# A change to a kernel

A Trainium2 kernel in raw Bass. Each change is traced through the code before it is run; then its result is given, and at the end why.

## The inputs

From the reference program:

~~~python
kernel_name = 'mk_decoder_preln_d1_seqx_r8_90e990'
~~~

The reference program's inputs, by name, type and shape:

~~~text
x: float32 [1, 1024, 128]
ctx_1024: float32 [1, 6404, 128]
L0_attn_down_w: float32 [128, 64]
L0_attn_down_b: float32 [64]
L0_attn_up_w: float32 [64, 128]
L0_attn_up_b: float32 [128]
L0_attn_norm1_w: float32 [64]
L0_attn_norm2_w: float32 [128]
L0_attn_qkv1_w: float32 [32, 96]
L0_attn_qkv1_b: float32 [96]
L0_attn_proj1_w: float32 [32, 32]
L0_attn_proj1_b: float32 [32]
L0_attn_rpb1: float32 [19, 8]
L0_attn_qkv2_w: float32 [32, 96]
L0_attn_qkv2_b: float32 [96]
L0_attn_proj2_w: float32 [32, 32]
L0_attn_proj2_b: float32 [32]
L0_attn_rpb2: float32 [39, 8]
L0_attn_ffn_w1: float32 [128, 256]
L0_attn_ffn_b1: float32 [256]
L0_attn_ffn_w2: float32 [256, 128]
L0_attn_ffn_b2: float32 [128]
L0_xattn_Wq: float32 [128, 128]
L0_ffn_router_w: float32 [128, 8]
L0_ffn_router_b: float32 [8]
L0_ffn_sw1: float32 [128, 256]
L0_ffn_sb1: float32 [256]
L0_ffn_sw2: float32 [256, 128]
L0_ffn_sb2: float32 [128]
L0_ffn_rw1: float32 [8, 128, 256]
L0_ffn_rb1: float32 [8, 256]
L0_ffn_rw2: float32 [8, 256, 128]
L0_ffn_rb2: float32 [8, 128]
~~~

## The kernel

This version passes the check below. Parts that the changes do not touch are left out, as marked.

~~~python
from contextlib import ExitStack
import concourse.bass as bass
from concourse import mybir
F32 = mybir.dt.float32
F32R = mybir.dt.float32r
BF16 = mybir.dt.bfloat16
ALU = mybir.AluOpType
ACT = mybir.ActivationFunctionType
AX = mybir.AxisListType
P = 128
T = 1024
D = 128
NT = T // P
HALVES = 2
TH = NT // HALVES
CH = T // HALVES
DI = 64
C = DI // 2
HD = 4
HID = 256
NC = HID // P
E = 8
EX = E + 1
QKV = 3 * C
DEEP = 3
MASKED = -(2.0 ** 100)
BRANCHES = (dict(w=10, groups=2, windows=(52, 51)), dict(w=20, groups=4, windows=(27, 25)))
# ... lines 28 to 34 left out
FRONT = -(-max(_b["windows"][0] * _b["w"] - _b["shift"] for _b in BRANCHES) // P)
PARTS = (slice(0, FRONT), slice(FRONT, NT))
BIAS_AT = (BRANCHES[1]["w"] * BRANCHES[1]["nh"] * BRANCHES[1]["w"], 0)
BIAS_SEL = BIAS_AT[0] + BRANCHES[0]["w"] * BRANCHES[0]["nh"] * BRANCHES[0]["w"]
BIAS_COLS = BIAS_SEL + 2 * P
BIAS_LOW, BIAS_MASK, BIAS_ROWS = 32, 64, 65
XCOLS = 640
MARGIN = BRANCHES[1]["shift"]
V_N2, V_B1, V_UPB, V_PB, V_N1, V_EB1 = 0, 1, 3, 4, 5, 7
NV = V_EB1 + EX * NC
R_DB, R_B2, R_RB = 0, DI, DI + D
NR = R_RB + E
K_ROWS = 0
K_COLS = K_ROWS + NR
NK = K_COLS + NV
L_FOLD = 0
L_CAUSAL = L_FOLD + 96
L_ROUTER = L_CAUSAL + P
L_TRI = L_ROUTER + E
L_FFN1 = L_TRI + E * E
L_FFN2 = L_FFN1 + HID
NL = L_FFN2 + HID
def spread(ap, axis, n):
    ap = ap.unsqueeze(axis)
    shape = list(ap.shape)
    shape[axis] = n
    return ap.broadcast_to(shape)
def decoder_layer(nc, x, ctx, first, consts, proj_up, up_w, qkv_w, bias, late, moe_w1, moe_w2,
                  moe_b2, out):
    with ExitStack() as stack:
        def sb(name, shape, dt=F32):
            return stack.enter_context(nc.sbuf_tensor(name, shape, dt))
        def sem(name):
            return stack.enter_context(nc.semaphore(name))
        ps = stack.enter_context(nc.psum_tensor("ps", [P, 8, 512], F32))
        x_sb = sb("x_sb", [P, NT, D])
        first_sb = sb("first_sb", [P, DI + P + P])
        down_sb, ident = first_sb[:, 0:DI + P], first_sb[:, DI + P:DI + 2 * P]
# ... lines 73 to 94 left out
        minus_half = sb("minus_half", [P, NT])
# ... lines 96 to 99 left out
        mv = sb("mv", [P, NT, 2])
        rstd0 = sb("rstd0", [P, NT])
        xn = sb("xn", [P, NT, D])
        xs = sb("xs", [P, NT, D])
        xi = sb("xi", [P, NT, DI])
        xi2 = sb("xi2", [P, NT, DI])
        ss = sb("ss", [P, NT])
        rstd1 = sb("rstd1", [P, NT])
        qkv = [[sb(f"qkv{b['w']}_{h}", [P, 3 * HD, b["w"], b["nh"]]) for h in range(2)] for b in BRANCHES]
        prod = [sb(f"prod{b['w']}", [P, HD + 1, n]) for b, n in zip(BRANCHES, elems)]
        half_ident = sb("half_ident", [P, P])
        sc = [prod[b][:, HD, :] for b in range(2)]
        stat = [sb(f"stat{b['w']}", [P, 2, b["w"] * b["nh"]]) for b in BRANCHES]
# ... lines 113 to 117 left out
        ss2 = [sb(f"ss2_{h}", [P, TH]) for h in range(2)]
        rstd2 = [sb(f"rstd2_{h}", [P, TH]) for h in range(2)]
# ... lines 120 to 125 left out
        mv2 = [sb(f"mv2_{h}", [P, TH, 2]) for h in range(2)]
        rstd3 = [sb(f"rstd3_{h}", [P, TH]) for h in range(2)]
# ... lines 128 to 138 left out
        mv3 = sb("mv3", [P, NT, 2])
        rstd4 = sb("rstd4", [P, NT])
# ... lines 141 to 149 left out
        xT_sb = acc[:].rearrange("p t d -> p (t d)")
# ... lines 151 to 157 left out
        with ExitStack() as early:
            hT, sq = [None] * HALVES, [None] * HALVES
            for h in range(HALVES):
                hT[h] = early.enter_context(nc.sbuf_tensor(f"hT_{h}", [P, CH], F32))
                sq[h] = early.enter_context(nc.sbuf_tensor(f"sq_{h}", [P, TH, D], F32))
        xf_hi, xf_lo = [None] * HALVES, [None] * HALVES
        for h in range(HALVES):
            xf_hi[h] = sb(f"xf_hi_{h}", [P, CH], F32R)
            xf_lo[h] = sb(f"xf_lo_{h}", [P, CH], F32R)
        ld_down = sem("ld_down")
        ld_x = [sem("ld_x_0"), sem("ld_x_1")]
        ld_vec = sem("ld_vec")
        ld_proj = sem("ld_proj")
        ld_ctx = sem("ld_ctx")
        ld_qkvw = sem("ld_qkvw")
        ld_bias = sem("ld_bias")
        ld_late = sem("ld_late")
        ld_w1 = sem("ld_w1")
# ... lines 176 to 182 left out
        w1_high_ready = sem("w1_high_ready")
        w1_low_ready = sem("w1_low_ready")
        xf_high_ready = sem("xf_high_ready")
        xf_low_ready = sem("xf_low_ready")
        bias_high = sem("bias_high")
        bias_ready = sem("bias_ready")
        xT_ps = sem("xT_ps")
        wqc_ps = sem("wqc_ps")
        wqc_ready = sem("wqc_ready")
        xT_ready = sem("xT_ready")
        setup_ps = sem("setup_ps")
        downc_ready = sem("downc_ready")
        pu_ready = sem("pu_ready")
        out_bias_ready = sem("out_bias_ready")
        stats0 = sem("stats0")
        rstd0_ready = sem("rstd0_ready")
        xi_ps = sem("xi_ps")
        xi_taken = sem("xi_taken")
        ss_ready = sem("ss_ready")
        rstd1_ready = sem("rstd1_ready")
# ... lines 203 to 210 left out
        qk_ps = [sem("qk10_ps"), sem("qk20_ps")]
# ... lines 212 to 226 left out
        ss2_ready = sem("ss2_ready")
        rstd2_ready = sem("rstd2_ready")
# ... lines 229 to 236 left out
        rstd3_ready = sem("rstd3_ready")
# ... lines 238 to 254 left out
        rstd4_ready = sem("rstd4_ready")
# ... lines 256 to 270 left out
        def qkv_bank(b, h):
            return 4 * h + 1 - b
        def window_sum(b, h):
            if b == 0:
                return ps[:, 4 * h + 1:4 * h + 2, 0:400]
            return ps[:, 4 * h + 2:4 * h + 4, 0:400]
        def window_out(b, h):
            return ps[:, 4 * h + 1 - b, 0:(HD + 1) * BRANCHES[b]["w"] * BRANCHES[b]["nh"]]
        def qk_parts(h):
            return HD if h == 0 else 2
        W1_CUTS = 3
        SLOTS = EX + 1
        BIAS_SLOT = 3
        def slot(h, e):
            return h * SLOTS + e + (e >= BIAS_SLOT)
        def slot_bank(n):
            return 2 + n % 2
        XF_PARTS = ((0, 3), (3, 4))
        def halved(b, h):
            return b == 1 or h == 1
        def bank(h, n):
            return 4 * h + n
        def pT_parts(t):
            if t < 4:
                return [("act" if t % 2 else "dve", 0, t + 1)]
            return [("dve", 0, 4), ("act", 4, t + 1)]
        def pT_bank(t, n):
            return 2 if t < TH else 4 if t % 2 == 0 else 5 if (t, n) == (7, 1) else 6
        def value_cols(t):
            return ps[:, bank(t // TH, 3), 0:D]
        def xf_place(t):
            return (4 * (t // TH), t % TH) if t % TH < 3 else (2 if t < TH else 6, 0)
        def pT_count(t, engine):
            return sum(e == engine for u in range(t + 1) for e, _, _ in pT_parts(u))
        def score_at(t, a):
            if t < TH:
                return (t % 2) * 512
            if t % 2 == 0:
                return (4 + a) * 512
            return 6 * 512 if a == 0 else 6 * 512 - P * (t - 3)
        def score_cols(t):
            n = P * (t + 1)
            at = min(score_at(t, a) for a in range(t // 4 + 1))
            return ps[:].rearrange("p b n -> p (b n)")[:, at:at + n]
        def key_at(t, k):
            if t < TH or t % 2 == 0:
                return k * P
            return (k - 4) * P if k >= 4 else (k + t - 3) * P
        def parts_before(t):
            return sum(len(pT_parts(u)) for u in range(t))
        @block.sync
        def _(sp):
            for n, part in enumerate(PARTS):
                sp.dma_start(x_sb[:, part, :], x[:, part, :]).then_inc(ld_x[n], 16)
            sp.dma_start(consts_sb[:], consts).then_inc(ld_vec, 16)
            sp.dma_start(ctx_sb, ctx).then_inc(ld_ctx, 16)
            sp.dma_start(bias_sb, bias).then_inc(ld_bias, 16)
            sp.dma_start(moe_w1_sb[:], moe_w1).then_inc(ld_w1, 16)
            sp.dma_start(late_sb[:], late).then_inc(ld_late, 16)
            sp.dma_start(moe_w2_sb[:], moe_w2).then_inc(ld_moe, 16)
            sp.dma_start(moe_b2_sb[:], moe_b2).then_inc(ld_moe, 16)
            out_v = out.rearrange("o (t p) d -> (o p) t d", p=P)
            for h in range(HALVES):
                for t in range(TH):
                    sp.wait_ge(moe_taken, slot(h, EX - 1) * TH + t + 1)
                    sp.dma_start(out_v[:, h * TH + t, :], acc[:, h * TH + t, :]).then_inc(stored, 16)
            sp.wait_ge(stored, 16 * NT)
        @block.gpsimd
        def _(pool):
            steps = [0]
            def step(ins):
                steps[0] += 1
                ins.then_inc(pool_step, 1)
            def settle():
                pool.wait_ge(pool_step, steps[0])
            step(pool.memset(minus_half[:], -0.5))
            pool.memset(pu[0][:], 0.0).then_inc(cleared, 1)
            pool.memset(pu[1][:], 0.0).then_inc(cleared, 1)
            settle()
            def rstd(dst, src, scale, eps, ready):
                step(pool.tensor_scalar(dst, src, scale, eps, ALU.mult, ALU.add))
                settle()
                pool.tensor_tensor(dst, dst, minus_half[:, 0:dst.shape[1]], ALU.pow).then_inc(ready, 1)
            def rstd0_pow(n):
                pool.wait_ge(stats0, PARTS[n].stop)
                rstd(rstd0[:, PARTS[n]], mv[:, PARTS[n], 1], 1.0, 1e-5, rstd0_ready)
            def xs_begin():
                pool.wait_ge(ld_vec, 16)
                for n in range(2):
                    pool.wait_ge(ld_x[n], 16)
                step(pool.tensor_tensor(xs[:], x_sb[:], spread(rows_sb[:, R_B2:R_B2 + D], 1, NT), ALU.add))
            def xn_tiles():
                pool.wait_ge(rstd0_ready, 2)
                for t in range(NT):
                    pool.tensor_scalar(xn[:, t, :], x_sb[:, t, :], mv[:, t, 0:1], rstd0[:, t:t + 1],
                                       ALU.subtract, ALU.mult).then_inc(xn_ready, 1)
            def rstd1_pow(n):
                pool.wait_ge(ss_ready, n + 1)
                rstd(rstd1[:, PARTS[n]], ss[:, PARTS[n]], 1.0 / DI, 1e-6, rstd1_ready)
            def w1_low(a):
                pool.wait_ge(w1_high_ready, 1)
                n = EX // W1_CUTS
                e = slice(a * n, (a + 1) * n)
                pool.tensor_tensor(w1_lo[:, e], moe_w1_sb[:, e], w1_hi[:, e].bitcast(F32),
                                   ALU.subtract).then_inc(w1_low_ready, 1)
            def clear():
                pool.memset(ox[1][:], 0.0).then_inc(cleared, 1)
                pool.memset(ox[0][:], 0.0).then_inc(cleared, 1)
                for h in range(HALVES):
                    pool.memset(wts[h][:], 1.0).then_inc(cleared, 1)
            def narrow():
                pool.wait_ge(ld_down, 16)
                pool.tensor_copy(ident16[:], ident).then_inc(casts, 1)
                pool.wait_ge(ld_late, 16)
                pool.tensor_copy(causal16[:], causal_sb).then_inc(casts, 1)
            def rstd2_pow(h):
                pool.wait_ge(ss2_ready, TH * (h + 1))
                rstd(rstd2[h][:], ss2[h][:], 1.0 / D, 1e-6, rstd2_ready)
            def xs_add(h):
                hs = slice(h * TH, (h + 1) * TH)
                pool.wait_ge(xp_ready, h + 1)
                if h == 0:
                    settle()
                pool.tensor_tensor(xs[:, hs, :], xs[:, hs, :], xp[h][:], ALU.add).then_inc(xs_ready, 1)
            def rstd3_pow(h):
                pool.wait_ge(stats2, TH * (h + 1))
                rstd(rstd3[h][:], mv2[h][:, :, 1], 1.0, 1e-5, rstd3_ready)
            def rstd4_pow(t):
                pool.wait_ge(stats3, t + 1)
                rstd(rstd4[:, t:t + 1], mv3[:, t, 1:2], 1.0, 1e-5, rstd4_ready)
            rstd0_pow(0)
            xs_begin()
            rstd0_pow(1)
            rstd1_pow(0)
            rstd1_pow(1)
            clear()
            w1_low(0)
            w1_low(1)
            narrow()
            xn_tiles()
            w1_low(2)
            xs_add(0)
            rstd2_pow(0)
            rstd3_pow(0)
            xs_add(1)
            rstd2_pow(1)
            rstd4_pow(0)
            rstd4_pow(1)
            rstd4_pow(2)
# ... lines 420 to 425 left out
        def window_part(b, h):
            a, z = BRANCHES[b]["first"]
            cut = BRANCHES[b]["windows"][0] * BRANCHES[b]["w"] - a
            src = ps[0:C, 2 + 2 * b:4 + 2 * b, :].rearrange("p a n -> p (a n)")
            if h == 0:
                return winT[b][0:C, a:a + cut], src[:, 0:cut]
            return winT[b][0:C, XCOLS + z + cut:XCOLS + z + T], src[:, cut:T]
        @block.scalar
        def _(act):
            act.dma_start(first_sb[:], first).then_inc(ld_down, 16)
            act.dma_start(qkvw_sb[:], qkv_w).then_inc(ld_qkvw, 16)
            act.dma_start(proj_up_sb[:], proj_up).then_inc(ld_proj, 16)
            act.dma_start(upb_sb[:], up_w).then_inc(ld_proj, 16)
            def downc_copy():
                act.wait_ge(setup_ps, 1)
                act.activation(downc[:], ps[:, 7, 0:DI], ACT.Copy).then_inc(downc_ready, 1)
            def wqc_copy():
                act.wait_ge(wqc_ps, 1)
                act.activation(wqc, ps[:, 7, DI:DI + P], ACT.Copy).then_inc(wqc_ready, 1)
            def xT_copy(a):
                act.wait_ge(xT_ps, a + 1)
                act.activation(xT_sb[:, a * 512:(a + 1) * 512], ps[:, 2 + a, :], ACT.Copy).then_inc(xT_ready, 1)
            def half_copy():
                act.wait_ge(ld_down, 16)
                act.activation(half_ident[:], ident, ACT.Copy, scale=0.5).then_inc(half_ready, 1)
            def bias_split():
                act.wait_ge(ld_bias, 16)
                act.activation(bias_parts[:], bias_sb, ACT.Copy).then_inc(bias_high, 1)
            def window_cols(b, h):
                act.wait_ge(win_ps[b], h + 1)
                act.wait_ge(win_clear, 4)
                act.wait_ge(ld_vec, 16)
                dst, src = window_part(b, h)
                act.activation(dst, src, ACT.Copy, scale=cols_sb[0:C, V_N1 + b:V_N1 + b + 1]).then_inc(win_ready[b], 1)
            def qkv_copy(b, h):
                br = BRANCHES[b]
                act.wait_ge(qkv_ps[b], h + 1)
                src = ps[:, qkv_bank(b, h), 0:br["w"] * br["cols"]]
                src = src.rearrange("p (i c h) -> p c i h", i=br["w"], c=3 * HD)
                act.activation(qkv[b][h][:], src, ACT.Copy).then_inc(qkv_act[b], 1)
            def k_copy():
                act.wait_ge(k_ps, 1)
                act.activation(kT[:].rearrange("p (a n) -> p a n", a=2), ps[:, 6:8, :], ACT.Copy).then_inc(k_ready, 1)
            def g_copy():
                act.wait_ge(g_ps, 1)
                act.activation(gT[:].rearrange("p (a n) -> p a n", a=2), ps[:, 6:8, :], ACT.Copy,
                               scale=float(D) ** -0.5).then_inc(g_ready, 1)
            def w1_high():
                act.wait_ge(ld_w1, 16)
                act.activation(w1_hi[:], moe_w1_sb[:], ACT.Copy).then_inc(w1_high_ready, 1)
            def pu_copy():
                act.wait_ge(setup_ps, 2)
                act.wait_ge(cleared, 2)
                for b in range(2):
                    for g in range(4):
                        r = slice(32 * g, 32 * g + 32)
                        act.activation(pu[b][r, g, :], ps[r, 0, 128 * b:128 + 128 * b], ACT.Copy).then_inc(pu_ready, 1)
                act.activation(out_bias[:], ps[:, 0, 256:257], ACT.Identity,
                               bias=cols_sb[:, V_UPB:V_UPB + 1]).then_inc(out_bias_ready, 1)
            def v_copy():
                act.wait_ge(v_ps, 1)
                act.activation(v_sb[:].rearrange("p (a t) d -> p a (t d)", a=2), ps[:, 6:8, :],
                               ACT.Copy).then_inc(v_ready, 1)
            def window_exp(b, h):
                act.wait_ge(sc_ready[b], h + 1)
                act.activation(sc[b], sc[b], ACT.Exp).then_inc(exp_ready[b], 1)
            def ox_copy(b, h):
                br = BRANCHES[b]
                w, n = br["w"], br["nh"] * HD
                act.wait_ge(vn_ready[b], h + 1)
                act.wait_ge(cleared, 4)
                if h:
                    act.wait_ge(ot_ps[b], h)
                for g in range(br["groups"]):
                    r = slice(g * br["slots"], (g + 1) * br["slots"])
                    act.activation(ox[b][r, 0:w, g * n:(g + 1) * n], vn[b][r].rearrange("p (i c) -> p i c", c=n),
                                   ACT.Copy).then_inc(ox_ready[b], 1)
            def ot_copy(b, h):
                act.wait_ge(ot_ps[b], h + 1)
                if h:
                    act.wait_ge(xc_ps[b], h)
                act.activation(ot[b][:], ps[:, bank(h, 1 - b), 0:ot[b].shape[1]], ACT.Copy).then_inc(ot_ready[b], 1)
            def xc20_copy(h):
                br = BRANCHES[1]
                act.wait_ge(xc_ps[1], h + 1)
                n = br["windows"][h]
                at = MARGIN - br["first"][h]
                for a in range(2):
                    src = ps[:, bank(h, 2 + a), :].rearrange("p (i c s) -> p i c s", i=2, s=br["slots"])
                    src = src[:, :, 0:br["chunks"], 0:n]
                    dst = xcT[:, at:at + n * br["w"]].rearrange("p (s c i) -> p i c s", c=br["chunks"], i=4)
                    act.activation(dst[:, 2 * a:2 * a + 2], src, ACT.Identity,
                                   bias=out_bias[:, 0:1]).then_inc(xc20_ready, 1)
            def xp_squares(h):
                act.wait_ge(xp_ready, h + 1)
                for t in range(TH):
                    act.activation(sq[h][:, t, :], xp[h][:, t, :], ACT.Square,
                                   accum_out=ss2[h][:, t:t + 1]).then_inc(ss2_ready, 1)
            def hT_copy(h):
                act.wait_ge(hT_ps, h + 1)
                act.activation(hT[h][:], ps[:, bank(h, 3), :], ACT.Copy,
                               scale=cols_sb[:, V_N2:V_N2 + 1]).then_inc(hT_ready, 1)
            def ffn_gelu(h, c):
                act.wait_ge(ffn_h_ps, h * NC + c + 1)
                act.activation(ffn_hid[h][:, c, :], ps[:, bank(h, c), :], ACT.Gelu,
                               bias=cols_sb[:, V_B1 + c:V_B1 + c + 1]).then_inc(ffn_h_ready, 1)
            def x1T_copy(h):
                act.wait_ge(x1T_ps, h + 1)
                act.activation(x1T[h][:], ps[:, bank(h, 3), :], ACT.Copy).then_inc(x1T_ready, 1)
            def softmax(t):
                h = t // TH
                act.wait_ge(max_ready, t + 1)
                if t >= 2:
                    act.wait_ge(pT_ps, parts_before(t - 1))
                n = P * (t + 1)
                act.activation(pr[:, t % 2, 0:n], score_cols(t), ACT.Exp, bias=nmx[:, t:t + 1],
                               scale=rstd3[h][:, t % TH:t % TH + 1],
                               accum_out=den[:, t:t + 1]).then_inc(p_ready, 1)
            def pT_copy(t):
                for n, (engine, a, z) in enumerate(pT_parts(t)):
                    if engine == "act":
                        act.wait_ge(pT_ps, parts_before(t) + n + 1)
                        if t >= 2:
                            act.wait_ge(pv_ps, t - 1)
                        else:
                            act.wait_ge(qkv_ps[1], HALVES)
                        act.activation(prT[:, t % 2, a * P:z * P], ps[:, pT_bank(t, n), 0:(z - a) * P],
                                       ACT.Copy).then_inc(pT_act, 1)
            def xfT_copy(h, n):
                a, z = XF_PARTS[n]
                act.wait_ge(xfT_ps, h * TH + z)
                at, k = xf_place(h * TH + a)
                act.activation(xfT[h][:, a * P:z * P], ps[:, at, k * P:(k + z - a) * P],
                               ACT.Copy).then_inc(xfT_ready, 1)
            def xf_high(h, n):
                a, z = XF_PARTS[n]
                act.wait_ge(xfT_ps, h * TH + z)
                act.wait_ge(ffn_ps, h + 1)
                at, k = xf_place(h * TH + a)
                act.activation(xf_hi[h][:, a * P:z * P], ps[:, at, k * P:(k + z - a) * P],
                               ACT.Copy).then_inc(xf_high_ready, 1)
            def router_exp(h):
                act.wait_ge(lg_ready, h + 1)
                act.activation(lg[h][:], lg[h][:], ACT.Exp).then_inc(lexp_ready, 1)
            def wT_copy(h):
                act.wait_ge(wT_ps, h + 1)
                act.activation(wT[h][:], ps[0:EX, slot_bank(h * SLOTS + BIAS_SLOT), :], ACT.Copy).then_inc(wT_ready, 1)
            def moe_gelu(h, e, c):
                k = h * EX + e
                act.wait_ge(moe_h_ps, k * NC + c + 1)
                if k >= DEEP:
                    act.wait_ge(moe_ps, k - DEEP + 1)
                else:
                    act.wait_ge(qkv_ps[0], HALVES)
                i = V_EB1 + e * NC + c
                act.activation(hid[:, k % DEEP, c, :], ps[:, c, :], ACT.Gelu,
                               bias=cols_sb[:, i:i + 1]).then_inc(moe_h_ready, 1)
            half_copy()
            downc_copy()
            xT_copy(0)
            xT_copy(1)
            wqc_copy()
            bias_split()
            k_copy()
            window_cols(0, 0)
            qkv_copy(1, 0)
            window_cols(0, 1)
# ... lines 593 to 687 left out
        def _(dve):
            steps = [0]
            def step(ins):
                steps[0] += 1
                ins.then_inc(dve_step, 1)
            def settle():
                dve.wait_ge(dve_step, steps[0])
            def win_margins(b):
                a, z = BRANCHES[b]["first"]
                cut = BRANCHES[b]["windows"][0] * BRANCHES[b]["w"] - a
                dve.memset(winT[b][0:C, 0:a], 0.0)
                dve.memset(winT[b][0:C, a + cut:XCOLS + z + cut], 0.0)
                dve.memset(winT[b][0:C, XCOLS + z + T:2 * XCOLS], 0.0).then_inc(win_clear, 1)
                dve.memset(winT[b][C:C + 1, :], 1.0).then_inc(win_clear, 1)
            def x_moments(n):
                part = PARTS[n]
                dve.wait_ge(ld_x[n], 16)
                for t in range(part.start, part.stop):
                    step(dve.bn_stats(st[:, t, :], x_sb[:, t, :]))
                settle()
                for t in range(part.start, part.stop):
                    dve.bn_aggr(mv[:, t, :], st[:, t, :]).then_inc(stats0, 1)
            def xi_squares(n):
                part = PARTS[n]
                tiles = part.stop - part.start
                dve.wait_ge(rstd0_ready, n + 1)
                dve.wait_ge(xi_ps, n + 1)
                dve.wait_ge(ld_vec, 16)
                dve.tensor_tensor(xi[:, part, :], ps[:, 1 - n, 0:tiles * DI].rearrange("p (t n) -> p t n", t=tiles),
                                  spread(rstd0[:, part], 2, DI), ALU.mult).then_inc(xi_taken, 1)
                dve.wait_ge(xi_taken, n + 1)
                step(dve.tensor_tensor(xi[:, part, :], xi[:, part, :], spread(rows_sb[:, R_DB:R_DB + DI], 1, tiles),
                                       ALU.add))
                settle()
                step(dve.tensor_tensor(xi2[:, part, :], xi[:, part, :], xi[:, part, :], ALU.mult))
                settle()
                dve.tensor_reduce(ss[:, part], xi2[:, part, :], AX.X, ALU.add).then_inc(ss_ready, 1)
            def xi_norm(n):
                part = PARTS[n]
                dve.wait_ge(ss_ready, n + 1)
                dve.wait_ge(rstd1_ready, n + 1)
                dve.tensor_tensor(xi2[:, part, :], xi[:, part, :], spread(rstd1[:, part], 2, DI),
                                  ALU.mult).then_inc(xin_ready, 1)
            def window_cols20():
                dve.wait_ge(win_clear, 4)
                dve.wait_ge(win_ps[1], 1)
                dst, src = window_part(1, 0)
                dve.tensor_scalar(dst, src, cols_sb[0:C, V_N1 + 1:V_N1 + 2], None, ALU.mult).then_inc(win_ready[1], 1)
            def bias_low():
                dve.wait_ge(bias_high, 1)
                low = slice(BIAS_LOW, BIAS_MASK)
                dve.tensor_tensor(bias_parts[low, 0:BIAS_SEL], bias_sb[low, 0:BIAS_SEL],
                                  bias_parts[low, 0:BIAS_SEL].bitcast(F32), ALU.subtract).then_inc(bias_ready, 1)
            SHAPE = "p (j i h) -> p j i h"
# ... lines 742 to 755 left out
            def window_pairs(b, h):
                settle()
                dve.tensor_tensor(prod[b][:, 0:2, :], prod[b][:, 0:2, :], prod[b][:, 2:4, :],
                                  ALU.add).then_inc(qk_ready[b], 1)
            def window_scores(b, h):
                w = BRANCHES[b]["w"]
                dve.wait_ge(qk_ps[b], h + 1)
                scores = window_sum(b, h).rearrange("p a (j r) -> p a j r", j=w // (b + 1))
                rows4 = sc[b].rearrange("p (a j r) -> p a j r", a=b + 1, j=w // (b + 1))
                top = stat[b][:, 0, :]
                step(dve.tensor_reduce(top, scores.rearrange("p a j r -> p r a j"), AX.XY, ALU.max))
                settle()
                dve.tensor_tensor(rows4, scores, spread(spread(top, 1, w // (b + 1)), 1, b + 1),
                                  ALU.subtract).then_inc(sc_ready[b], 1)
            def window_weighted(b, h, d):
                br = BRANCHES[b]
                w, nh = br["w"], br["nh"]
                if d == 0:
                    dve.wait_ge(exp_ready[b], h + 1)
                v = qkv[b][h][:, 2 * HD + d]
                dve.tensor_tensor(prod[b][:, d, :].rearrange(SHAPE, i=w, h=nh), sc[b].rearrange(SHAPE, i=w, h=nh),
                                  spread(v, 2, w), ALU.mult).then_inc(wv_ready[b], 1)
            def value_add(b, h):
                dve.wait_ge(wv_ready[b], HD * (h + 1))
                n = elems[b] // 2
                dve.tensor_tensor(prod[b][:, :, 0:n], prod[b][:, :, 0:n], prod[b][:, :, n:2 * n],
                                  ALU.add).then_inc(va_ready[b], 1)
            def window_values(b, h):
                br = BRANCHES[b]
                w, nh = br["w"], br["nh"]
                dve.wait_ge(wv_ps[b], h + 1)
                values = window_out(b, h).rearrange("p (d r) -> p d r", d=HD + 1)
                step(dve.reciprocal(stat[b][:, 1, :], values[:, HD, :]))
                settle()
                if h:
                    dve.wait_ge(ox_ready[b], br["groups"] * h)
                dve.tensor_tensor(vn[b][:].rearrange("p (r d) -> p d r", d=HD), values[:, 0:HD],
                                  spread(stat[b][:, 1, :], 1, HD), ALU.mult).then_inc(vn_ready[b], 1)
# ... lines 794 to 807 left out
            def xp_add(h):
                hs = slice(h * TH, (h + 1) * TH)
                dve.wait_ge(xc_tok_ps, h + 1)
                dve.wait_ge(xn_ready, TH * (h + 1))
                dve.tensor_tensor(xp[h][:], ps[:, bank(h, 2), :].rearrange("p (t d) -> p t d", t=TH), xn[:, hs, :],
                                  ALU.add).then_inc(xp_ready, 1)
            def xp_norm(h):
                dve.wait_ge(rstd2_ready, h + 1)
                dve.tensor_tensor(sq[h][:], xp[h][:], spread(rstd2[h][:], 2, D), ALU.mult).then_inc(h_ready, 1)
            def moments(src, h, stats):
                for t in range(TH):
                    step(dve.bn_stats(st2[h][:, t, :], src[:, t, :]))
                settle()
                for t in range(TH):
                    dve.bn_aggr(mv2[h][:, t, :], st2[h][:, t, :]).then_inc(stats, 1)
            def x1_moments(h):
                dve.wait_ge(ffn_ps, h + 1)
                dve.wait_ge(xs_ready, h + 1)
                dve.tensor_tensor(x1[h][:], ps[:, bank(h, 2), :].rearrange("p (t d) -> p t d", t=TH),
                                  xs[:, h * TH:(h + 1) * TH, :], ALU.add).then_inc(x1_ready, 1)
                dve.wait_ge(x1_ready, h + 1)
                moments(x1[h], h, stats2)
            def row_max(t):
                h = t // TH
                dve.wait_ge(s_ps, t + 1)
                step(dve.tensor_reduce(nmx[:, t:t + 1], score_cols(t), AX.X, ALU.max, negate=True))
                settle()
                dve.wait_ge(rstd3_ready, h + 1)
                dve.tensor_tensor(nmx[:, t:t + 1], nmx[:, t:t + 1], rstd3[h][:, t % TH:t % TH + 1],
                                  ALU.mult).then_inc(max_ready, 1)
            def pT_copy(t):
                for n, (engine, a, z) in enumerate(pT_parts(t)):
                    if engine == "dve":
                        dve.wait_ge(pT_ps, parts_before(t) + n + 1)
                        if t >= 2:
                            dve.wait_ge(pv_ps, t - 1)
                        else:
                            dve.wait_ge(qkv_ps[1], HALVES)
                        dve.tensor_copy(prT[:, t % 2, a * P:z * P],
                                        ps[:, pT_bank(t, n), 0:(z - a) * P]).then_inc(pT_dve, 1)
            def x2_tile(t):
                h = t // TH
                dve.wait_ge(p_ready, t + 1)
                step(dve.reciprocal(rden[:, t:t + 1], den[:, t:t + 1]))
                settle()
                dve.wait_ge(pv_ps, t + 1)
                dve.scalar_tensor_tensor(x2[h][:, t % TH, :], value_cols(t), rden[:, t:t + 1],
                                         x1[h][:, t % TH, :], ALU.mult, ALU.add).then_inc(x2_ready, 1)
            def x2_moments(t):
                h = t // TH
                dve.wait_ge(x2_ready, t + 1)
                step(dve.bn_stats(st2[h][:, t % TH, :], x2[h][:, t % TH, :]))
                settle()
                dve.bn_aggr(mv3[:, t, :], st2[h][:, t % TH, :]).then_inc(stats3, 1)
            def x2_norm(t):
                h = t // TH
                dve.wait_ge(stats3, t + 1)
                dve.wait_ge(rstd4_ready, t + 1)
                dve.tensor_scalar(xl[h][:, t % TH, :], x2[h][:, t % TH, :], mv3[:, t, 0:1], rstd4[:, t:t + 1],
                                  ALU.subtract, ALU.mult).then_inc(xf_ready, 1)
            def xf_low(h, n):
                a, z = XF_PARTS[n]
                dve.wait_ge(xf_high_ready, 2 * h + n + 1)
                dve.wait_ge(xfT_ready, 2 * h + n + 1)
                dve.tensor_tensor(xf_lo[h][:, a * P:z * P], xfT[h][:, a * P:z * P],
                                  xf_hi[h][:, a * P:z * P].bitcast(F32), ALU.subtract).then_inc(xf_low_ready, 1)
            def router_logits(h):
                dve.wait_ge(lg_ps, h + 1)
                logits = ps[:, bank(h, 3), 0:TH * E].rearrange("p (t e) -> p t e", t=TH)
                step(dve.tensor_tensor(lg[h][:], logits, spread(rows_sb[:, R_RB:R_RB + E], 1, TH), ALU.add))
                settle()
                step(dve.tensor_reduce(lmx[h][:], lg[h][:], AX.X, ALU.max))
                settle()
                dve.tensor_tensor(lg[h][:], lg[h][:], spread(lmx[h][:], 2, E), ALU.subtract).then_inc(lg_ready, 1)
# ... lines 882 to 901 left out
            def shared_add(h):
                dve.wait_ge(xf_ready, TH * (h + 1))
                dve.wait_ge(x2_ready, TH * (h + 1))
                dve.wait_ge(moe_ps, h * EX + 1)
                dve.tensor_tensor(x2[h], ps[:, slot_bank(slot(h, 0)), :].rearrange("p (t d) -> p t d", t=TH), x2[h],
                                  ALU.add).then_inc(moe_taken, TH)
            def bias_add(h):
                n = h * SLOTS + BIAS_SLOT
                dve.wait_ge(b2_ps, h + 1)
                dve.wait_ge(moe_taken, n * TH)
                dve.tensor_tensor(x2[h], ps[:, slot_bank(n), :].rearrange("p (t d) -> p t d", t=TH), x2[h],
                                  ALU.add).then_inc(moe_taken, TH)
            def moe_add(h, e):
                n = slot(h, e)
                if e == 1:
                    dve.wait_ge(wts_ready, h + 1)
                dve.wait_ge(moe_taken, n * TH)
                dve.wait_ge(moe_ps, h * EX + e + 1)
                for t in range(TH):
                    g = h * TH + t
                    dve.scalar_tensor_tensor(acc[:, g, :], ps[:, slot_bank(n), t * D:(t + 1) * D], wts[h][:, t, e:e + 1],
                                             acc[:, g, :], ALU.mult, ALU.add).then_inc(moe_taken, 1)
            win_margins(1)
            win_margins(0)
            x_moments(0)
            x_moments(1)
            xi_squares(0)
            xi_squares(1)
            xi_norm(0)
            window_cols20()
            bias_low()
# ... lines 933 to 1053 left out
        def _(pe):
            def mm(dst, lhs, rhs, start=True, stop=True):
                return pe.matmul(dst, lhs, rhs, start=start, stop=stop)
            def idle_columns(n):
                pe.wait_ge(cleared, 1)
                zeros = pu[0][:].rearrange("p i d -> p (i d)")
                for _ in range(n):
                    mm(ps[:, 6, :], zeros[:, 0:P], zeros)
            def centre():
                pe.wait_ge(ld_down, 16)
                mm(ps[:, 7, 0:DI], down_sb[:, DI:DI + P], down_sb[:, 0:DI]).then_inc(setup_ps, 1)
            def query_centre():
                pe.wait_ge(ld_down, 16)
                pe.wait_ge(ld_ctx, 16)
                pe.wait_ge(downc_ready, 1)
                mm(ps[:, 7, DI:DI + P], wqT_sb, down_sb[:, DI:DI + P]).then_inc(wqc_ps, 1)
            def x_columns(a):
                pe.wait_ge(ld_down, 16)
                pe.wait_ge(ld_x[a], 16)
                for t in range(4 * a, 4 * a + 4):
                    last = pe.transpose(ps[:, 2 + a, (t % 4) * P:(t % 4 + 1) * P], x_sb[:, t, :], ident)
                last.then_inc(xT_ps, 1)
            def xi_rows(n):
                pe.wait_ge(xT_ready, 2)
                pe.wait_ge(downc_ready, 1)
                for t in range(PARTS[n].start, PARTS[n].stop):
                    at = (t - PARTS[n].start) * DI
                    last = mm(ps[:, 1 - n, at:at + DI], xT_sb[:, t * P:(t + 1) * P], downc[:])
                last.then_inc(xi_ps, 1)
            def keys(a):
                pe.wait_ge(ld_ctx, 16)
                pe.wait_ge(downc_ready, 1)
                pe.wait_ge(wqc_ready, 1)
                last = mm(ps[:, 6 + a, :], wqT_sb, ctxT_sb[:, a * 512:(a + 1) * 512])
                if a == 1:
                    last.then_inc(k_ps, 1)
            def channels(b, n):
                pe.wait_ge(xin_ready, n + 1)
                if n:
                    pe.wait_ge(win_ready[b], 1)
                for t in range(PARTS[n].start, PARTS[n].stop):
                    last = pe.transpose(ps[0:C, 2 + 2 * b + t // 4, (t % 4) * P:(t % 4 + 1) * P],
                                        xi2[:, t, b * C:(b + 1) * C], ident)
                last.then_inc(win_ps[b], 1)
# ... lines 1098 to 1116 left out
            def scores_side(a):
                pe.wait_ge(k_ready, 1)
                last = mm(ps[:, 6 + a, :], wqc, kT[:, a * 512:(a + 1) * 512])
                if a == 1:
                    last.then_inc(g_ps, 1)
            def proj_up():
                pe.wait_ge(ld_proj, 32)
                pe.wait_ge(ld_vec, 16)
                pe.wait_ge(qkv_act[1], 1)
                for b in range(2):
                    mm(ps[:, 0, 128 * b:128 + 128 * b], projT_sb[:, b, :], up_sb[:, b, :])
                mm(ps[:, 0, 256:257], upb_sb[:], cols_sb[0:DI, V_PB:V_PB + 1]).then_inc(setup_ps, 1)
            def qk_sum(b, h, n):
                banks = window_sum(b, h)
# ... lines 1131 to 1167 left out
            def v_rows():
                pe.wait_ge(g_ready, 1)
                for t in range(NT):
                    last = pe.transpose(ps[:, 6 + t // 4, (t % 4) * P:(t % 4 + 1) * P], kT[:, t * P:(t + 1) * P], ident)
                last.then_inc(v_ps, 1)
            def out_columns(b, h):
                br = BRANCHES[b]
                pe.wait_ge(ox_ready[b], br["groups"] * (h + 1))
                if h == 0:
                    pe.wait_ge(ld_late, 16)
                s = br["slots"]
                fold_ap = fold_sb[:, 0:64] if b == 0 else fold_sb[:, 64:96]
                for c in range(br["chunks"]):
                    last = mm(ps[:, bank(h, 1 - b), c * s:(c + 1) * s],
                              ox[b][:, 4 * c:4 * c + 4, :].rearrange("p i c -> p (i c)"), fold_ap)
                last.then_inc(ot_ps[b], 1)
            def out_project(b, h):
                br = BRANCHES[b]
                s, n = br["slots"], br["chunks"]
                pe.wait_ge(ot_ready[b], h + 1)
                if b == 0:
                    pe.wait_ge(ot_ready[1], h + 1)
                at = bank(h, 2 * b)
                for i in range(4):
                    cols = (n if i < 2 or br["w"] % 4 == 0 else n - 1) * s
                    last = mm(ps[:, at + i // 2, (i % 2) * 256:(i % 2) * 256 + cols], pu[b][:, i, :], ot[b][:, 0:cols])
                last.then_inc(xc_ps[b], 1)
            def to_tokens(h):
                pe.wait_ge(xc_ready, 4 * (h + 1))
                pe.wait_ge(xc20_ready, 2 * (h + 1))
                for t in range(TH):
                    at = MARGIN + (h * TH + t) * P
                    last = pe.transpose(ps[:, bank(h, 2), t * P:(t + 1) * P], xcT[:, at:at + P], ident)
                last.then_inc(xc_tok_ps, 1)
            def h_columns(h):
                pe.wait_ge(h_ready, h + 1)
                for t in range(TH):
                    last = pe.transpose(ps[:, bank(h, 3), t * P:(t + 1) * P], sq[h][:, t, :], ident)
                last.then_inc(hT_ps, 1)
            def ffn_hidden(h, c):
                pe.wait_ge(hT_ready, h + 1)
                mm(ps[:, bank(h, c), :], ffn_w1_sb[:, c * P:(c + 1) * P], hT[h][:]).then_inc(ffn_h_ps, 1)
            def ffn_output(h):
                pe.wait_ge(xp_ready, h + 1)
                pe.wait_ge(ffn_h_ready, NC * (h + 1))
                for t in range(TH):
                    for c in range(NC):
                        last = mm(ps[:, bank(h, 2), t * D:(t + 1) * D], ffn_hid[h][:, c, t * P:(t + 1) * P],
                                  ffn_w2_sb[:, c, :], start=(c == 0), stop=(c == NC - 1))
                last.then_inc(ffn_ps, 1)
            def x1_columns(h):
                pe.wait_ge(x1_ready, h + 1)
                for t in range(TH):
                    last = pe.transpose(ps[:, bank(h, 3), t * P:(t + 1) * P], x1[h][:, t, :], ident)
                last.then_inc(x1T_ps, 1)
# ... lines 1223 to 1245 left out
            def columns_copied(t, n):
                before = [e for u in range(t) for e, _, _ in pT_parts(u)] + [e for e, _, _ in pT_parts(t)[:n]]
                if before.count("act"):
                    pe.wait_ge(pT_act, before.count("act"))
                if before.count("dve"):
                    pe.wait_ge(pT_dve, before.count("dve"))
            def p_columns(t, n):
                pe.wait_ge(p_ready, t + 1)
                if t % TH == 0:
                    pe.wait_ge(x1_ready, t // TH + 1)
                columns_copied(t, n)
                _, a, z = pT_parts(t)[n]
                for k in range(a, z):
                    last = pe.transpose(ps[:, pT_bank(t, n), (k - a) * P:(k - a + 1) * P],
                                        pr[:, t % 2, key_at(t, k):key_at(t, k) + P], ident)
                last.then_inc(pT_ps, 1)
            def values(t):
                columns_copied(t, len(pT_parts(t)))
                if t == 0:
                    pe.wait_ge(v_ready, 1)
                if t % TH:
                    pe.wait_ge(x2_ready, t)
                for k in range(t + 1):
                    last = mm(value_cols(t), prT[:, t % 2, k * P:(k + 1) * P], v_sb[:, k, :],
                              start=(k == 0), stop=(k == t))
                last.then_inc(pv_ps, 1)
            def xf_columns(t):
                pe.wait_ge(xf_ready, t + 1)
                if t == 0:
                    pe.wait_ge(p_ready, TH - 1)
                elif t == TH:
                    columns_copied(NT - 1, 0)
                elif t % TH == TH - 1:
                    columns_copied(t, len(pT_parts(t)))
                at, n = xf_place(t)
                pe.transpose(ps[:, at, n * P:(n + 1) * P], xl[t // TH][:, t % TH, :], ident).then_inc(xfT_ps, 1)
            def router_logits(h):
                pe.wait_ge(xfT_ready, 2 * (h + 1))
                pe.wait_ge(ld_late, 16)
                for t in range(TH):
                    last = mm(ps[:, bank(h, 3), t * E:(t + 1) * E], xfT[h][:, t * P:(t + 1) * P], router_sb)
                last.then_inc(lg_ps, 1)
            def weight_rows(h):
                n = h * SLOTS + BIAS_SLOT
                pe.wait_ge(wts_ready, h + 1)
                pe.wait_ge(moe_taken, (n - 1) * TH)
                for t in range(TH):
                    last = pe.transpose(ps[0:EX, slot_bank(n), t * P:(t + 1) * P], wts[h][:, t, :], ident)
                last.then_inc(wT_ps, 1)
            def expert_bias(h):
                pe.wait_ge(wT_ready, h + 1)
                pe.wait_ge(ld_moe, 32)
                for t in range(TH):
                    last = mm(ps[:, slot_bank(h * SLOTS + BIAS_SLOT), t * D:(t + 1) * D], wT[h][:, t * P:(t + 1) * P],
                              moe_b2_sb[:])
                last.then_inc(b2_ps, 1)
            def hidden(h, e, c):
# ... lines 1303 to 1314 left out
                if e == 0:
                    pe.wait_ge(xf_low_ready, 2 * (h + 1))
                mm(ps[:, c, :], w1_hi[:, e, cols], xf_lo[h][:], start=False).then_inc(moe_h_ps, 1)
            def output(h, e):
                k, n = h * EX + e, slot(h, e)
# ... lines 1320 to 1327 left out
                for t in range(TH):
                    for c in range(NC):
                        last = mm(ps[:, slot_bank(n), t * D:(t + 1) * D], hid[:, k % DEEP, c, t * P:(t + 1) * P],
                                  moe_w2_sb[:, e, c, :], start=(c == 0), stop=(c == NC - 1))
                last.then_inc(moe_ps, 1)
            centre()
            x_columns(0)
            x_columns(1)
            xi_rows(0)
            query_centre()
            xi_rows(1)
            keys(0)
            keys(1)
            channels(1, 0)
# ... lines 1342 to 1490 left out
def kernel(**inputs):
# ... lines 1492 to 1496 left out
    def attn(name):
        return a["L0_attn_" + name]
    def moe(name):
        return a["L0_ffn_" + name]
    def grouped(n, groups):
        w = np.concatenate([attn(f"qkv{n}_w"), attn(f"qkv{n}_b")[None]], 0)
        return w.reshape(C + 1, 3, groups, -1, HD).transpose(0, 2, 1, 4, 3).reshape(C + 1, QKV)
    bias = np.zeros((BIAS_ROWS, BIAS_COLS), f)
# ... lines 1505 to 1516 left out
    cols = np.zeros((P, NV), f)
# ... lines 1518 to 1526 left out
    fold = np.concatenate([slot[:, None] % br["slots"] == np.arange(br["slots"]) for br in BRANCHES], 1).astype(f)
    tri = np.tile(np.tril(np.ones((E, E), f), -1).reshape(1, -1), (P, 1))
    causal = np.triu(np.full((P, P), MASKED, f), 1)
    w2 = np.concatenate([moe("sw2")[None], moe("rw2")], 0)
    arrays = {
        "x": a["x"][0].reshape(NT, P, D).transpose(1, 0, 2),
        "ctx": np.concatenate([a["ctx_1024"][0, :T].T, a["L0_xattn_Wq"].T], 1),
        "first": np.concatenate([attn("down_w"), (np.eye(P) - 1.0 / P).astype(f), np.eye(P, dtype=f)], 1),
        "consts": np.concatenate([np.tile(rows, (P, 1)), cols], 1),
        "proj_up": np.stack([np.stack([np.tile(attn(f"proj{n}_w").T, (1, 4)) for n in (1, 2)], 1),
                             attn("up_w").reshape(2, C, D).transpose(1, 0, 2)], 1),
        "up_w": attn("up_w"),
        "qkv_w": np.stack([grouped(n, br["groups"]) for n, br in zip((1, 2), BRANCHES)], 1),
# ... lines 1540 to 1548 left out
    args = {n: nc.dram_tensor("in_" + n, v.shape, F32, kind="ExternalInput").ap() for n, v in arrays.items()}
    out = nc.dram_tensor("out", (1, T, D), F32, kind="ExternalOutput").ap()
    decoder_layer(nc, out=out, **args)
# ... lines 1552 to 1554 left out
~~~

## The check

Each version is built for the chip and then run in the instruction-level simulator with its race detector on. The run must end, and the outputs must be finite and agree with the reference within bounds. A version can fail by a data race, a semaphore race, a deadlock, NaN or inf, wrong values, a read of memory that it has not written, or a refusal by the build. The simulator fills memory that was never written with NaN and refuses most reads of bytes that still belong to an earlier tile.

## Change 1, to the kernel above

~~~diff
--- before.py
+++ after.py
@@ -59,7 +59,7 @@
     shape = list(ap.shape)
     shape[axis] = n
     return ap.broadcast_to(shape)
-def decoder_layer(nc, x, ctx, first, consts, proj_up, up_w, qkv_w, bias, late, moe_w1, moe_w2,
+def decoder_layer(nc, x, xT, ctx, first, consts, proj_up, up_w, qkv_w, bias, late, moe_w1, moe_w2,
                   moe_b2, out):
     with ExitStack() as stack:
         def sb(name, shape, dt=F32):
@@ -166,6 +166,7 @@
             xf_lo[h] = sb(f"xf_lo_{h}", [P, CH], F32R)
         ld_down = sem("ld_down")
         ld_x = [sem("ld_x_0"), sem("ld_x_1")]
+        ld_xT = [sem("ld_xT_0"), sem("ld_xT_1")]
         ld_vec = sem("ld_vec")
         ld_proj = sem("ld_proj")
         ld_ctx = sem("ld_ctx")
@@ -186,10 +187,8 @@
         xf_low_ready = sem("xf_low_ready")
         bias_high = sem("bias_high")
         bias_ready = sem("bias_ready")
-        xT_ps = sem("xT_ps")
         wqc_ps = sem("wqc_ps")
         wqc_ready = sem("wqc_ready")
-        xT_ready = sem("xT_ready")
         setup_ps = sem("setup_ps")
         downc_ready = sem("downc_ready")
         pu_ready = sem("pu_ready")
@@ -321,7 +320,9 @@
         @block.sync
         def _(sp):
             for n, part in enumerate(PARTS):
+                cols = slice(part.start * P, part.stop * P)
                 sp.dma_start(x_sb[:, part, :], x[:, part, :]).then_inc(ld_x[n], 16)
+                sp.dma_start(xT_sb[:, cols], xT[:, cols]).then_inc(ld_xT[n], 16)
             sp.dma_start(consts_sb[:], consts).then_inc(ld_vec, 16)
             sp.dma_start(ctx_sb, ctx).then_inc(ld_ctx, 16)
             sp.dma_start(bias_sb, bias).then_inc(ld_bias, 16)
@@ -347,13 +348,11 @@
             pool.memset(pu[0][:], 0.0).then_inc(cleared, 1)
             pool.memset(pu[1][:], 0.0).then_inc(cleared, 1)
             settle()
-            def rstd(dst, src, scale, eps, ready):
-                step(pool.tensor_scalar(dst, src, scale, eps, ALU.mult, ALU.add))
-                settle()
-                pool.tensor_tensor(dst, dst, minus_half[:, 0:dst.shape[1]], ALU.pow).then_inc(ready, 1)
+            def rstd(dst, src, eps, ready):
+                pool.scalar_tensor_tensor(dst, src, eps, minus_half[:, 0:dst.shape[1]], ALU.add, ALU.pow).then_inc(ready, 1)
             def rstd0_pow(n):
                 pool.wait_ge(stats0, PARTS[n].stop)
-                rstd(rstd0[:, PARTS[n]], mv[:, PARTS[n], 1], 1.0, 1e-5, rstd0_ready)
+                rstd(rstd0[:, PARTS[n]], mv[:, PARTS[n], 1], 1e-5, rstd0_ready)
             def xs_begin():
                 pool.wait_ge(ld_vec, 16)
                 for n in range(2):
@@ -366,7 +365,7 @@
                                        ALU.subtract, ALU.mult).then_inc(xn_ready, 1)
             def rstd1_pow(n):
                 pool.wait_ge(ss_ready, n + 1)
-                rstd(rstd1[:, PARTS[n]], ss[:, PARTS[n]], 1.0 / DI, 1e-6, rstd1_ready)
+                rstd(rstd1[:, PARTS[n]], ss[:, PARTS[n]], 1e-6, rstd1_ready)
             def w1_low(a):
                 pool.wait_ge(w1_high_ready, 1)
                 n = EX // W1_CUTS
@@ -385,7 +384,7 @@
                 pool.tensor_copy(causal16[:], causal_sb).then_inc(casts, 1)
             def rstd2_pow(h):
                 pool.wait_ge(ss2_ready, TH * (h + 1))
-                rstd(rstd2[h][:], ss2[h][:], 1.0 / D, 1e-6, rstd2_ready)
+                rstd(rstd2[h][:], ss2[h][:], 1e-6, rstd2_ready)
             def xs_add(h):
                 hs = slice(h * TH, (h + 1) * TH)
                 pool.wait_ge(xp_ready, h + 1)
@@ -394,10 +393,10 @@
                 pool.tensor_tensor(xs[:, hs, :], xs[:, hs, :], xp[h][:], ALU.add).then_inc(xs_ready, 1)
             def rstd3_pow(h):
                 pool.wait_ge(stats2, TH * (h + 1))
-                rstd(rstd3[h][:], mv2[h][:, :, 1], 1.0, 1e-5, rstd3_ready)
+                rstd(rstd3[h][:], mv2[h][:, :, 1], 1e-5, rstd3_ready)
             def rstd4_pow(t):
                 pool.wait_ge(stats3, t + 1)
-                rstd(rstd4[:, t:t + 1], mv3[:, t, 1:2], 1.0, 1e-5, rstd4_ready)
+                rstd(rstd4[:, t:t + 1], mv3[:, t, 1:2], 1e-5, rstd4_ready)
             rstd0_pow(0)
             xs_begin()
             rstd0_pow(1)
@@ -442,9 +441,6 @@
             def wqc_copy():
                 act.wait_ge(wqc_ps, 1)
                 act.activation(wqc, ps[:, 7, DI:DI + P], ACT.Copy).then_inc(wqc_ready, 1)
-            def xT_copy(a):
-                act.wait_ge(xT_ps, a + 1)
-                act.activation(xT_sb[:, a * 512:(a + 1) * 512], ps[:, 2 + a, :], ACT.Copy).then_inc(xT_ready, 1)
             def half_copy():
                 act.wait_ge(ld_down, 16)
                 act.activation(half_ident[:], ident, ACT.Copy, scale=0.5).then_inc(half_ready, 1)
@@ -520,7 +516,7 @@
                 act.wait_ge(xp_ready, h + 1)
                 for t in range(TH):
                     act.activation(sq[h][:, t, :], xp[h][:, t, :], ACT.Square,
-                                   accum_out=ss2[h][:, t:t + 1]).then_inc(ss2_ready, 1)
+                                   scale=float(D) ** -0.5, accum_out=ss2[h][:, t:t + 1]).then_inc(ss2_ready, 1)
             def hT_copy(h):
                 act.wait_ge(hT_ps, h + 1)
                 act.activation(hT[h][:], ps[:, bank(h, 3), :], ACT.Copy,
@@ -582,8 +578,6 @@
                                bias=cols_sb[:, i:i + 1]).then_inc(moe_h_ready, 1)
             half_copy()
             downc_copy()
-            xT_copy(0)
-            xT_copy(1)
             wqc_copy()
             bias_split()
             k_copy()
@@ -719,7 +713,7 @@
                 step(dve.tensor_tensor(xi[:, part, :], xi[:, part, :], spread(rows_sb[:, R_DB:R_DB + DI], 1, tiles),
                                        ALU.add))
                 settle()
-                step(dve.tensor_tensor(xi2[:, part, :], xi[:, part, :], xi[:, part, :], ALU.mult))
+                step(dve.scalar_tensor_tensor(xi2[:, part, :], xi[:, part, :], 1.0 / DI, xi[:, part, :], ALU.mult, ALU.mult))
                 settle()
                 dve.tensor_reduce(ss[:, part], xi2[:, part, :], AX.X, ALU.add).then_inc(ss_ready, 1)
             def xi_norm(n):
@@ -1067,14 +1061,8 @@
                 pe.wait_ge(ld_ctx, 16)
                 pe.wait_ge(downc_ready, 1)
                 mm(ps[:, 7, DI:DI + P], wqT_sb, down_sb[:, DI:DI + P]).then_inc(wqc_ps, 1)
-            def x_columns(a):
-                pe.wait_ge(ld_down, 16)
-                pe.wait_ge(ld_x[a], 16)
-                for t in range(4 * a, 4 * a + 4):
-                    last = pe.transpose(ps[:, 2 + a, (t % 4) * P:(t % 4 + 1) * P], x_sb[:, t, :], ident)
-                last.then_inc(xT_ps, 1)
             def xi_rows(n):
-                pe.wait_ge(xT_ready, 2)
+                pe.wait_ge(ld_xT[n], 16)
                 pe.wait_ge(downc_ready, 1)
                 for t in range(PARTS[n].start, PARTS[n].stop):
                     at = (t - PARTS[n].start) * DI
@@ -1331,8 +1319,6 @@
                                   moe_w2_sb[:, e, c, :], start=(c == 0), stop=(c == NC - 1))
                 last.then_inc(moe_ps, 1)
             centre()
-            x_columns(0)
-            x_columns(1)
             xi_rows(0)
             query_centre()
             xi_rows(1)
@@ -1530,6 +1516,7 @@
     w2 = np.concatenate([moe("sw2")[None], moe("rw2")], 0)
     arrays = {
         "x": a["x"][0].reshape(NT, P, D).transpose(1, 0, 2),
+        "xT": a["x"][0].T,
         "ctx": np.concatenate([a["ctx_1024"][0, :T].T, a["L0_xattn_Wq"].T], 1),
         "first": np.concatenate([attn("down_w"), (np.eye(P) - 1.0 / P).astype(f), np.eye(P, dtype=f)], 1),
         "consts": np.concatenate([np.tile(rows, (P, 1)), cols], 1),
~~~

### Trace

1. The hunks, in order.
- `decoder_layer` gains an argument `xT`.
- New semaphores `ld_xT[0..1]`. `xT_ps` and `xT_ready` are removed.
- The sync queue gains two DMAs into `xT_sb`, a view of `acc`, by `PARTS` columns.
- Pool `rstd` shrinks from two instructions and a `settle()` to one `scalar_tensor_tensor`. It loses its `scale`, and its five callers follow.
- ACT loses `xT_copy` (reads of PSUM banks 2 and 3, writes of `xT_sb`), its definition and both calls.
- `xp_squares` gains `scale=float(D) ** -0.5`.
- DVE `xi_squares` forms `xi2` with a `1.0 / DI` factor.
- PE loses `x_columns` and its two calls, and `xi_rows` waits on `ld_xT[n]`.
- The host adds the array `"xT"`.

2. Shape and content of `xT`. `x` is built from `a["x"][0].reshape(NT, P, D)`, so `a["x"][0]` holds 1024 by 128 values, token by channel. Its transpose is [128, 1024]. The old path transposed `x_sb[:, t, :]` ([token p, channel d]) into columns `t*128..t*128+127`, putting channel on the partition and token `t*128+p` on the column. `xT[d, t*128+p]` is the same element. The dictionary key `xT` matches the new argument through `**args`. The array is a transposed numpy view, but `"x"` is also one (`.transpose(1, 0, 2)`), and both go through the same array handling and the `dram_tensor("in_" + n, v.shape, ...)` call.

3. Do the DMA ranges cover what each `xi_rows(n)` reads? The branch shifts are not printed, so FRONT is symbolic. `PARTS` is `(0:FRONT, FRONT:8)`. With FRONT = 5, DMA 0 fills columns 0..639 and DMA 1 fills 640..1023. `xi_rows(0)` reads `t*P:(t+1)*P` for t = 0..4, that is 0..639. `xi_rows(1)` reads t = 5..7, 640..1023. For any FRONT both sides use the same `PARTS[n]`, so the cuts agree. The line `pe.wait_ge(ld_xT[n], 16)` waits for the full count of one DMA on its own semaphore. The Trainium skill's DMA page says that only the full 16 means the data has landed, and that sharing one semaphore between two transfers is the danger. Neither semaphore is shared.

4. Does the earlier write into `acc` meet another access? The DMA now writes at kernel start, where ACT used to write later. The printed accesses of `acc` are the `moe_add` accumulation and the output stores, both far down the chain. The allocation and first initialisation of `acc` are partly left out. Printed Pool and DVE prologues touch `minus_half`, `pu`, `winT`, `st`, `mv` and `xs`, none of them under the name `acc`. On the later side, a writer ordered after the `xi_rows` reads is also after both DMAs, since PE waited on each before reading. The growth in SBUF is nil, and the semaphore count is two out, two in.

5. Removed PE waits: `ld_down` and `ld_x[a]` in `x_columns`, `xT_ready >= 2` in `xi_rows`. Is any still needed?
- `centre()` comes first and carries `pe.wait_ge(ld_down, 16)`, covering `ident` and `down_sb` for all later PE work.
- The printed PE code no longer reads `x_sb`. DVE waits on `ld_x[n]` in `x_moments`, and Pool waits on both in `xs_begin`.
- `downc` is covered by `pe.wait_ge(downc_ready, 1)`, kept in `xi_rows`.
- `xT_ready` also told PE that the earlier ACT `half_copy` was done. `half_copy` still increments `half_ready`. Its reader in `qk_sum` is left out. On the printed ACT queue, `half_copy` precedes `downc_copy`, and PE waits on `downc_ready` in `xi_rows`. ACT is strict FIFO, so the same knowledge remains.

6. PSUM. Banks 2 and 3 lose a writer and a reader, so `channels(0, n)` has one predecessor fewer. `centre` writes bank 7 columns 0..63, ACT reads them in `downc_copy`, and `query_centre` writes bank 7 only after `downc_ready`. `keys(1)` overwrites bank 7 after `wqc_ready`. `xi_rows(0)` writes bank 1 and `xi_rows(1)` bank 0, at most 512 columns each. No ordering for bank 7 ran through the removed copies.

7. Deadlock check. PE: `centre`, `xi_rows(0)` needs `ld_xT[0]` and `downc_ready`. ACT: `half_copy`, `downc_copy` needs `setup_ps` 1, which `centre` gives. Then `query_centre` gives `wqc_ps`, which `wqc_copy` awaits, giving `wqc_ready` for `keys`. The sync DMAs wait on nothing. No cycle.

8. The new `rstd`. Argument order, from the `moe_add` call: `(in0 op0 scalar) op1 in1`. Here it is `(src + eps) pow minus_half`, that is 1/sqrt(src + eps), matching the old value when `src` is already scaled. Shapes, for n = 0: `rstd0[:, PARTS[n]]` [128, 5], `mv[:, PARTS[n], 1]` [128, 5] at step 2, `minus_half[:, 0:5]`. For `rstd4`, all are [128, 1]. All operands are fp32 in SBUF, so Pool touches no PSUM. `pow` with a tensor exponent already runs on Pool in the old `tensor_tensor`. Whether the builder admits `scalar_tensor_tensor` on Pool is something the Trainium skill does not say. It describes Pool instructions as software on the Q7 cores and states no exclusion. This stays a residual risk.

9. Lost `settle()` calls. The old one waited for the first half of `rstd` and, incidentally, for every earlier `step`. Who depended on that?
- `minus_half`: the prologue's `settle()` follows its memset, and remains.
- `xs_begin` is a `step`, making `steps[0]` 2. `xs_add(0)` has its own `if h == 0: settle()`, waiting for 2 before its in-place read of `xs`. `xs_add(1)` comes later on the same queue, after that wait.
- `xn_tiles` reads `rstd0` after `pool.wait_ge(rstd0_ready, 2)`, which the two pow instructions themselves increment.
The ready counts are unchanged, 1 per call, in total: `rstd0_ready` 2, `rstd1_ready` 2, `rstd2_ready` 2.

10. Scales. `rstd1`: old sum(xi²)/64 + 1e-6. New `xi2` is (xi·1/64)·xi, reduced to the same mean. The `settle()` calls around it remain, and `xi_norm` overwrites `xi2` only after `ss_ready` and `rstd1_ready`. `rstd2`: Square(x·128^-0.5) accumulates x²/128. `sq[h]` holds scaled squares, but `xp_norm` rewrites it after `rstd2_ready` and before `h_columns` reads it. `rstd0`, `rstd3` and `rstd4` had scale 1.0. No factor is lost or doubled; only rounding differs.

11. Forecast. No certain fault appears. The riskiest new access is the early DMA into `acc` read by PE, closed by `pe.wait_ge(ld_xT[n], 16)` over identical column ranges. The remaining doubts are admission of the fused Pool instruction by the build and the left-out lines around `acc`. A pass is expected.

Verdict before the run: it passes the check (chance of passing: 85 in 100).

### Result

The version was refused by the build.

~~~text
ValueError: I-87: Engine Pool is invalid for TensorScalarPtr instruction. Must be DVE. A scalar_tensor_tensor runs only on the Vector engine (DVE), and the compiler refuses the program. Use nc.vector.scalar_tensor_tensor
  line 339, in decoder_layer: @block.gpsimd
  line 400, in _: rstd0_pow(0)
  line 355, in rstd0_pow: rstd(rstd0[:, PARTS[n]], mv[:, PARTS[n], 1], 1e-5, rstd0_ready)
  line 352, in rstd: pool.scalar_tensor_tensor(dst, src, eps, minus_half[:, 0:dst.shape[1]], ALU.add, ALU.pow).then_inc(ready, 1)
~~~

## Trying a fix

Step 8 left open whether Pool admits scalar_tensor_tensor; I-87 answers no: it must be DVE. The refused call is line 352, in rstd, reached from rstd0_pow(0). The repair must form (src + eps) pow minus_half from Pool instructions, with a settle() between; mending rstd serves all five callers at once.

~~~diff
--- before.py
+++ after.py
@@ -350,5 +350,7 @@
             settle()
             def rstd(dst, src, eps, ready):
-                pool.scalar_tensor_tensor(dst, src, eps, minus_half[:, 0:dst.shape[1]], ALU.add, ALU.pow).then_inc(ready, 1)
+                step(pool.tensor_scalar(dst, src, eps, None, ALU.add))
+                settle()
+                pool.tensor_tensor(dst, dst, minus_half[:, 0:dst.shape[1]], ALU.pow).then_inc(ready, 1)
             def rstd0_pow(n):
                 pool.wait_ge(stats0, PARTS[n].stop)
~~~

Pool now runs only tensor_scalar and tensor_tensor, both already used there, and settle() orders the read of dst after its write. The ready counts stay as they were, and the scales stay in the squares. The new risk is the one-operation form with None on Pool, printed only for DVE. A second fault may have been hidden, most likely around the early xT_sb DMAs and left-out accesses of acc, but the printed waits make that unlikely. Chance of passing: 89 in 100.

The patched version passed the check.

The pass confirms that `scalar_tensor_tensor` on Pool was the only fault the check saw, and that a one-operation `tensor_scalar` with `None` builds there; nothing ran on a chip. The patch cures the fault for the check and gives up the single-instruction `rstd`, while the moved scales and the `xT` loads stay. "Pool now runs only tensor_scalar and tensor_tensor" holds inside `rstd` alone: Pool also runs `memset` and `tensor_copy`.

## Why change 1 failed

The deciding rule comes from the build's message: the engine must admit the instruction itself, and shapes, dtypes and ALU operations play no part in the refusal. Before the change, a Pool `tensor_scalar` did the multiply and add, and a Pool `tensor_tensor` did the `pow`. Both are admitted there, which protected these lines.

On a chip. The build refuses this version, so no program exists and nothing reaches a chip.

The trace in hindsight. Step 8 met the deciding line and kept it as a residual risk. It leaned on `pow` already running in a Pool `tensor_tensor`, but that concerns an ALU operation and a different instruction. Step 11 then left the point as a doubt beside an expected pass.

The printed code gave a hint. Before the change, the printed Pool lines issue only `memset`, `tensor_scalar`, `tensor_tensor` and `tensor_copy`, while every printed `scalar_tensor_tensor` (`x2_tile`, `moe_add`) is on `dve`. That is evidence rather than the rule itself, which the message supplies.

The step's other doubt-free claim, that the fused arithmetic is (src + eps) pow minus_half, fits the patched version, which computes the same in two instructions and passes.

One smaller slip: step 8 treats [128, 5] as fact although the shifts behind `FRONT` are not printed. Step 5 infers completion of `half_copy` from ACT's FIFO together with PE's wait on `downc_ready`, and that inference holds; `half_ready` is a further signal. Its conclusion that the change takes nothing away stands too, since the old inference from `xT_ready` rested on the same queue order. The count in step 9 holds: `xs_begin` makes `steps[0]` 2. The early DMAs into `acc` and the moved scales, which the trace accepted, pass in the patched version.

To carry over. Before a change gives an engine a new kind of instruction, check that the engine admits that instruction; an ALU operation already used there in another instruction does not show it. A `scalar_tensor_tensor` runs only on DVE, so the build refuses it on Pool.
